# A change to a kernel

A Trainium2 kernel in raw Bass. Each change is traced through the code before it is run; then its result is given, and at the end why.

## The inputs

The reference program's inputs, by name, type and shape:

~~~text
x: float32 [2, 2048, 640]
ctx_2048: float32 [2, 154, 1024]
fside_Bx4x4_0: float32 [2, 4, 4]
L0_xattn_w_q: float32 [640, 640]
L0_xattn_w_k: float32 [1024, 640]
L0_xattn_w_v: float32 [1024, 640]
L0_xattn_w_k_ip: float32 [1024, 640]
L0_xattn_w_v_ip: float32 [1024, 640]
L0_xattn_w_out: float32 [640, 640]
L0_xattn_b_out: float32 [640]
~~~

## The kernel

This version passes the check below. Parts that the changes do not touch are left out, as marked.

~~~python
from contextlib import ExitStack
import numpy as np
import concourse.bass as bass
from concourse import mybir
F32 = mybir.dt.float32
F32R = mybir.dt.float32r
BF16 = mybir.dt.bfloat16
F16 = mybir.dt.float16
ALU = mybir.AluOpType
ACT = mybir.ActivationFunctionType
AX_X = mybir.AxisListType.X
P = 128
BATCHES, SEQ, D = 2, 2048, 640
CTX, CTX_D = 154, 1024
HEADS, DH = 20, 32
IP = 8
DUMMIES = 4
TEXT = CTX - IP
REM = TEXT - P
TAIL = REM + IP
NEG = -10000.0
SCALE = float(np.float32(1.0) / np.sqrt(np.float32(DH)))
KC = D // P
CC = CTX_D // P
GROUPS = HEADS // 4
QB = 256
# ... lines 27 to 29 left out
VW = DH + 1
V_PARTS = 3
VB = VW + DH
VALUES = VB + DH
P_SLOTS = 3
HALF = D // 2
ROW_MASK, ROW_MAX = 96, 104
# ... lines 37 to 42 stand in the diff
    (BACK, "AUX", 0), (BACK, "S", 3, 0, 0), (BACK, "S", 3, 0, 1), (FRONT, "Q", 0), (BACK, "S", 3, 1, 0),
    (BACK, "S", 3, 1, 1), (FRONT, "Q", 1), (BACK, "S", 4, 0, 0), (BACK, "S", 4, 0, 1), (BACK, "ST", 0, 2),
    (BACK, "ST", 1, 2), (BACK, "ST", 0, 0), (BACK, "S", 4, 1, 0), (BACK, "S", 4, 1, 1), (BACK, "ST", 0, 1),
    (BACK, "ST", 1, 0), (FRONT, "Q", 2), (BACK, "AUX", 1), (BACK, "ST", 2, 2), (BACK, "ST", 1, 1), (BACK, "PV", 0, 0),
    (BACK, "ST", 2, 0), (BACK, "ST", 2, 1), (BACK, "PV", 0, 1), (FRONT, "Q", 3), (BACK, "ST", 3, 0),
    (BACK, "PV", 1, 0), (BACK, "ST", 3, 2), (BACK, "ST", 3, 1), (BACK, "PV", 1, 1), (BACK, "PV", 2, 0),
    (BACK, "PV", 2, 1), (BACK, "ST", 4, 0), (BACK, "ST", 4, 1), (BACK, "PV", 3, 0), (BACK, "PV", 3, 1),
    (BACK, "ST", 4, 2), (FRONT, "Q", 4), (BACK, "PV", 4, 0), (FRONT, "S", 0, 0, 0), (BACK, "AT", 0, 0),
# ... lines 51 to 82 left out
    (BACK, "AUX", 0), (NEXT, "XIN"), (BACK, "XRES"), (BACK, "AUX", 1), (FRONT, "STK", 0), (FRONT, "STK", 1),
    (BACK, "STORE", 0), (BACK, "STORE", 1),
]
SP_FIRST = [(FRONT, "STK", 0), (NEXT, "XIN"), (FRONT, "STK", 1)]
# ... lines 87 to 99 stand in the diff
GENERAL_BANKS, ST_BANKS = 3, 3
SCORES = {"S": 1}
ST_TURN = {s[2:]: n for n, s in enumerate(s for s in STEPS if s[1] == "ST")}
ST_ALL = len(ST_TURN)
AHEAD = {NEXT: 1, FRONT: 0, BACK: -1}
def uses(stage, table):
    return sum(table.get(s[1], 0) for s in STEPS if s[0] == stage)
# ... lines 107 to 115 left out
        self.front, self.back, self.next = (stage in stages for stage in (FRONT, BACK, NEXT))
        self.batch = {FRONT: front_batch, BACK: back_batch, NEXT: None}
# ... lines 118 to 142 left out
        return max(sc for _, kind, args, _, sc in self.steps() if kind == "S" and args[0] == (SET_A, SET_B)[n][-1])
# ... lines 144 to 153 left out
def attention_kernel(nc, x, ctx, boxes, wq, wk, wv, wk_ip, wv_ip, wo, b_out,
# ... lines 155 to 158 left out
    with ExitStack() as stack:
        def sb(name, shape, dt=F32, where=stack):
            return where.enter_context(nc.sbuf_tensor(name, shape, dt))
        def sem(name):
            return stack.enter_context(nc.semaphore(name))
        ident = sb("ident", [P, P])
        with ExitStack() as setup:
            wq_raw, wo_raw = sb("wq_raw", [P, KC, D], where=setup), sb("wo_raw", [P, 2 * KC, D], where=setup)
        wq_lo = sb("wq_lo", [P, KC, D], F32R)
        wo_both = sb("wo_both", [P, 2 * KC, D], F32R)
        wo_hi, wo_lo = wo_both[:, 0:KC, :], wo_both[:, KC:2 * KC, :]
        wq_hi = sb("wq_hi", [P, KC, D], F32R)
# ... lines 171 to 176 left out
        v_tail = [sb(f"v_tail{b}", [P, GROUPS, 8 * VW]) for b in range(BATCHES)]
# ... lines 178 to 186 left out
        with ExitStack() as setup:
            with ExitStack() as first:
                ctx_main = sb("ctx_main", [P, BATCHES, CTX_D], where=first)
                ctx_rest = sb("ctx_rest", [P, CTX_D], where=first)
            w_k_ip = sb("w_k_ip", [P, CC, D], where=setup)
        q_stack = sb("q_stack", [P, HEADS, QB], F32R)
        with ExitStack() as setup:
            k_hi, k_lo = (sb(name, [P, GROUPS, BATCHES, CTX], F32R, setup) for name in ("k_hi", "k_lo"))
            v_left = sb("v_left", [P, 512], where=setup)
            rest_t = sb("rest_t", [P, CC, BATCHES * TAIL], where=setup)
            pick = sb("pick", [16, BATCHES * IP], BF16, setup)
            with ExitStack() as first:
                small = sb("small", [16, 256], where=first)
            v_rest_ip = sb("v_rest_ip", [P, GROUPS, DH], where=setup)
        aux_rows = [sb("aux_a", [16 * len(SET_A), QB], F32R), sb("aux_b", [16 * len(SET_B), QB], F32R)]
        p_lo = sb("p_lo", [P, P_SLOTS, 4, QB], F16)
        p_hi = sb("p_hi", [P, P_SLOTS, 4, QB], F16)
        p_tail = sb("p_tail", [P, P_SLOTS, QB])
        inv_den = sb("inv_den", [P, QT, 8])
        with ExitStack() as setup:
            w_kv = sb("w_kv", [P, CC, D], where=setup)
        at_hi = [sb(f"at_hi_{u}", [P, QT, P * (c1 - c0)], F32R) for u, (c0, c1) in enumerate(AT_CHUNKS)]
        at_lo = [sb(f"at_lo_{u}", [P, QT, P * (c1 - c0)], F32R) for u, (c0, c1) in enumerate(AT_CHUNKS)]
        x_res = sb("x_res", [P, QT, D])
        out_sb = sb("out_sb", [P, QT, D])
        with ExitStack() as setup:
            ctx_t = sb("ctx_t", [P, CC, BATCHES * TEXT], where=setup)
            v_rest = sb("v_rest", [P, GROUPS, 2, DH], where=setup)
        o_parts = sb("o_parts", [P, QT, 12, DH])
        attn = sb("attn", [P, QT, D])
        bias = sb("bias", [P, D])
        key_pick = sb("key_pick", [P, BATCHES * IP])
        w_v_ip = wo_raw[:, 0:CC, :]
        inside = wo_raw[0:9, CC:2 * KC, :].bitcast(BF16).rearrange("p a b -> p (a b)")[:, 0:SEQ]
        psum = stack.enter_context(nc.psum_tensor("psum", [P, 8 * 512], F32))
        bank = [psum[:, 512 * i:512 * (i + 1)] for i in range(8)]
        general, scores, scores_t = bank[0:3], bank[3:5], bank[5:8]
        product_1 = [psum[:, 512 * i:512 * i + 8 * VB].rearrange("p (e d) -> p e d", d=VB)[:, :, 0:VW]
                     for i in range(GENERAL_BANKS)]
        product_2 = [general[i][:, 0:4 * VB].rearrange("p (e d) -> p e d", d=VB)[:, :, VW:VB] for i in range(GENERAL_BANKS)]
# ... lines 227 to 231 left out
        s_wv, s_wv_ip, s_wq, s_wo, s_wk_ip = sem("wv_in"), sem("wv_ip_in"), sem("wq_in"), sem("wo_in"), sem("wk_ip_in")
        s_ones, s_bias, s_fill, s_ktail_zero = sem("ones_in"), sem("bias_in"), sem("filled"), sem("k_tail_zero")
        s_ones_all, s_ip_rows, s_ip_zero = sem("ones_copied"), sem("k_ip_rows_ready"), sem("k_ip_rows_zero")
        s_ctx_tr, s_ctx_t, s_ctx_t_act = sem("ctx_transposed"), sem("ctx_t_ready"), sem("ctx_t_ready_act")
        s_kp, s_khi, s_klo = sem("k_product"), sem("k_hi_ready"), sem("k_lo_ready")
        s_kst = [sem(f"k_stack{b}_in") for b in range(BATCHES)]
        s_vp, s_vc, s_ktail = sem("v_product"), sem("v_copied"), sem("k_tail_ready")
        s_vt = [sem(f"v_tail{b}_in") for b in range(BATCHES)]
        s_vsplit = sem("v_split")
        s_wsplit_hi, s_wsplit = sem("w_hi_ready"), sem("w_lo_ready")
        s_msk, s_cnt, s_mval = sem("mask_chain"), sem("mask_counts"), sem("mask_values")
# ... lines 243 to 251 left out
        st_ready, exp_done = sem("scores_t_ready"), sem("exp_done")
        pv_ready, recip_done, norm_done, att_done = sem("pv_ready"), sem("recip_done"), sem("normalised"), sem("attn_ready")
        at_ready, ah_done, al_done = ([sem(f"{name}_{u}") for u in range(2)]
# ... lines 255 to 261 left out
        def k_bank(g):
            return bank[{K_IP: 7, K_IP_T: 5}.get(g, 5 + g % 3)]
# ... lines 264 to 269 left out
        def _(sp):
            for b in range(BATCHES):
                sp.dma_start(ctx_main[:, b, :], ctx[b, 0:P, :]).then_inc(s_ctx[b], 16)
            for g in range(GROUPS):
                sp.dma_start(w_kv[:, :, P * g:P * (g + 1)], column_group(wk, g)).then_inc(s_wk[g], 16)
            sp.dma_start(x_in[:], x_rows[0:QB, :].rearrange("(a p) d -> p a d", p=P)).then_inc(x_loaded, 16)
            sp.wait_ge(s_ctx_tr, 2 * BATCHES + 1)
            sp.dma_start(w_k_ip[:], wk_ip.rearrange("(c p) n -> p c n", p=P)).then_inc(s_wk_ip, 16)
            sp.dma_start(wq_raw[:], wq.rearrange("(c p) n -> p c n", p=P)).then_inc(s_wq, 16)
            for g in range(GROUPS):
                sp.wait_ge(s_kp, g + 1)
                sp.dma_start(w_kv[:, :, P * g:P * (g + 1)], column_group(wv, g)).then_inc(s_wv, 16)
            def keys_to_stack(b):
                for row, src in K_PARTS:
# ... lines 284 to 303 stand in the diff
            def body(it):
                t = it.t
                if not it.back:
                    sp.wait_ge(s_klo, GROUPS + 1)
                    sp.wait_ge(stored, 16 * BATCHES)
                    keys_to_stack(0)
                for stage, kind, args, gen, sc in it.steps(SP_STEPS if it.back else SP_FIRST):
                    if kind == "AUX":
                        n = args[0]
                        sp.wait_ge(aux_freed, t * 2 - 2 + n + 1)
                        for i, g in enumerate((SET_A, SET_B)[n]):
# ... lines 315 to 326 stand in the diff
                                     ).then_inc(xr_loaded, 16)
                    if kind == "STK":
                        n = args[0]
                        groups = (SET_A, SET_B)[n]
                        g0, g1 = groups[0], groups[-1] + 1
                        sp.wait_ge(q_freed, t * GROUPS + g1)
                        if it.back:
                            sp.wait_ge(st_ready, t * ST_ALL - ST_ALL + 1 + max(ST_TURN[(g, u)] for g in groups for u in range(3)))
                        for row, part in STACK_PARTS:
                            src = q_hi if part == "hi" else q_lo
                            for j in range(4):
                                sp.dma_start(q_stack[row:row + DH, 4 * g0 + j:4 * g1:4, :].bitcast(F32),
                                             src[DH * j:DH * (j + 1), g0:g1, :].bitcast(F32)).then_inc(stack_in[n], 16)
                        src = mask_dram[:, bass.ds(t * QB, QB)].unsqueeze(1).to_broadcast([IP, 4 * len(groups), QB])
                        sp.dma_start(q_stack[ROW_MASK:ROW_MAX, 4 * g0:4 * g1, :].bitcast(F32), src
                                     ).then_inc(stack_in[n], 16)
                    if kind == "STORE":
                        qt = args[0]
# ... lines 345 to 351 stand in the diff
        def _(pool):
            nc.gpsimd.memset(inside, 1.0).then_inc(s_ones_row, 1)
            nc.gpsimd.memset(max_parts[0][:].bitcast(mybir.dt.uint32), 0).then_inc(s_fill, 1)
            for b in range(BATCHES):
                nc.gpsimd.memset(v_main[b][:, :, DH:VW], 1.0).then_inc(s_fill, 1)
# ... lines 357 to 361 left out
            for b in range(BATCHES):
                rows = slice(ROW_MASK, STACK)
# ... lines 364 to 368 left out
            for b in range(BATCHES):
                groups = slice(1 - b, GROUPS)
                nc.gpsimd.tensor_copy(v_tail[b][:, groups, :], v_tail[0][:, 0, :].unsqueeze(1).to_broadcast(
                    [P, GROUPS - 1 + b, 8 * VW])).then_inc(s_ones_all, 1)
            pool.wait_ge(s_ones_all, BATCHES)
            for b in range(BATCHES):
                pool.wait_ge(s_kst[b], 16 * 12)
                for j in range(4):
                    nc.gpsimd.tensor_copy(k_tail[b][0:STACK, j:HEADS:4, 32 * j:32 * j + TAIL],
                                          k_stack[b][0:STACK, j:HEADS:4, P:CTX].bitcast(F32)).then_inc(s_ktail, 1)
            pool.wait_ge(s_bias, 16)
            def body(it):
                t = it.t
                for stage, kind, args, gen, sc in it.steps(POOL_STEPS):
# ... lines 383 to 386 left out
                    if kind == "PV":
                        g, qt = args
                        pool.wait_ge(norm_first, t * 10 - 10 + 2 * g + qt + 1)
                        cols = attn[:, qt, P * g:P * (g + 1)].rearrange("p (h d) -> p h d", d=DH)
# ... lines 391 to 394 left out
                        nc.gpsimd.tensor_tensor(cols, cols, o_parts[:, qt, 8:12, :], ALU.add).then_inc(att_done, 1)
            iterations(pool, body)
        @block.scalar
        def _(act):
            act.dma_start(ident[:], c_ident).then_inc(s_ident, 16)
            for b in range(BATCHES):
                act.dma_start(ctx_rest[REM * b:REM * (b + 1), :], ctx[b, P:TEXT, :]).then_inc(s_ctx_rest, 16)
                o = BATCHES * REM + IP * b
                act.dma_start(ctx_rest[o:o + IP, :], ctx[b, TEXT:CTX, :]).then_inc(s_ctx_rest, 16)
            act.dma_start(small[0:8, 0:4], boxes.rearrange("b m c -> (b m) c")).then_inc(s_grid, 16)
            act.dma_start(small[0:8, 8:8 + GRID_W + GRID_H], c_grid).then_inc(s_grid, 16)
            act.dma_start(small[0:9, 128:128 + BATCHES * IP], c_pick).then_inc(s_grid, 16)
            act.dma_start(row_raw[ROW_MASK:STACK, :], c_rows).then_inc(s_row_raw, 16)
            act.dma_start(v_tail[0][:, 0, :], c_ones).then_inc(s_ones, 16)
            for b in range(BATCHES):
# ... lines 410 to 415 stand in the diff
                                     k_bank(g)[:, 0:BATCHES * TEXT].rearrange("p (b k) -> p b k", b=BATCHES),
                                     ACT.Copy, scale=SCALE).then_inc(s_khi, 1)
                if g in (2, 4):
# ... lines 419 to 424 stand in the diff
                rows = slice(32 * j, 32 * j + BATCHES * IP)
                nc.scalar.activation(k_ip_rows[rows, :, j, :], k_bank(K_IP)[rows, 0:GROUPS * DH].rearrange("p (g d) -> p g d", d=DH),
                                     ACT.Copy).then_inc(s_ip_rows, 1)
            act.wait_ge(s_kp, K_IP_T + 1)
            for b in range(BATCHES):
# ... lines 430 to 448 stand in the diff
                    if keys == "ip":
                        for j in range(4):
                            rows = slice(32 * j, 32 * j + BATCHES * IP)
                            last = nc.scalar.activation(v_rest_ip[rows, :, :].rearrange("p g d -> p (g d)"),
                                                        ps[rows, 0:GROUPS * DH], ACT.Copy)
                        last.then_inc(s_vc, 1)
                    elif keys == "rest":
                        for half in range(2):
                            rows = slice(64 * half, 64 * half + BATCHES * REM)
                            last = nc.scalar.activation(v_rest[rows, :, :, :].rearrange("p g j d -> p (g j d)"),
                                                        ps[rows, 0:2 * GROUPS * DH], ACT.Copy)
                        last.then_inc(s_vc, 1)
                    else:
                        b = 0 if keys == "batch 0" else 1
                        nc.scalar.activation(v_main[b][:, c0 // DH:c1 // DH, 0:DH],
                                             ps[:, 0:c1 - c0].rearrange("p (h d) -> p h d", d=DH), ACT.Copy).then_inc(s_vc, 1)
            def x_high(u, count, ps):
                c0, c1 = X_CHUNKS[u]
# ... lines 467 to 484 stand in the diff
                        if args[0] == 0:
                            act.wait_ge(q_ready, t * GROUPS + GROUPS)
                        x_high(args[0], t * NX + NX + args[0] + 1, bank_a)
                    if kind == "Q":
# ... lines 489 to 491 left out
                        if it.back:
                            act.wait_ge(stack_in[n], t * (16 * N_STACK_DMAS))
                        nc.scalar.activation(q_hi[:, g, :], bank_a[:, 0:QB], ACT.Copy).then_inc(qh_done, 1)
# ... lines 495 to 505 left out
                    if kind == "AT":
# ... lines 507 to 509 left out
                        nc.scalar.activation(at_hi[u][:, qt, :], scores_t[u][:, 0:P * (c1 - c0)], ACT.Copy
                                             ).then_inc(ah_done[u], 1)
            iterations(act, body)
        @block.vector
# ... lines 514 to 519 stand in the diff
            nc.vector.tensor_scalar(gy, ys, box[:, 1:2], None, ALU.is_ge).then_inc(s_msk, 1)
            dve.wait_ge(s_msk, 1)
# ... lines 522 to 537 stand in the diff
                                    gy.unsqueeze(2).to_broadcast([8, GRID_H, GRID_W]),
                                    gx.unsqueeze(1).to_broadcast([8, GRID_H, GRID_W]), ALU.mult).then_inc(s_msk, 1)
            dve.wait_ge(s_ident, 16)
            nc.vector.tensor_reduce(key_pick[:], ident[:].rearrange("p (j r) -> p r j", r=32)[:, 0:BATCHES * IP, :], AX_X, ALU.add
                                    ).then_inc(s_key_pick, 1)
            def mask_values(first, end):
                for n in range(first, end):
                    dve.wait_ge(s_cnt, n + 1)
                    if n == 4:
                        dve.wait_ge(stored, 16)
# ... lines 548 to 569 stand in the diff
                    cols = slice(P * n, P * (n + 1))
                    nc.vector.tensor_tensor(wq_lo[:, :, cols], wq_raw[:, :, cols], wq_hi[:, :, cols].bitcast(F32), ALU.subtract
                                            ).then_inc(s_wsplit, 1)
                else:
# ... lines 574 to 584 stand in the diff
                    left = v_left[:, 0:c1 - c0].rearrange("p (h d) -> p h d", d=DH)
                    done = V_PARTS * V_SPLIT_TURN[n]
                    if done:
                        dve.wait_ge(s_vsplit, done)
                    nc.vector.tensor_tensor(left, v_bank(n)[:, 0:c1 - c0].rearrange("p (h d) -> p h d", d=DH), first,
                                            ALU.subtract).then_inc(s_vsplit, 1)
                    dve.wait_ge(s_vsplit, done + 1)
                    nc.vector.tensor_copy(second, left).then_inc(s_vsplit, 1)
                    dve.wait_ge(s_vsplit, done + 2)
                    nc.vector.tensor_tensor(third, left, second, ALU.subtract).then_inc(s_vsplit, 1)
            def x_low(u, count, ps):
                c0, c1 = X_CHUNKS[u]
                dve.wait_ge(xh_done, count)
# ... lines 598 to 607 stand in the diff
                    dve.wait_ge(s_fill, 1 + BATCHES)
                for stage, kind, args, gen, sc in it.steps(DVE_STEPS):
                    if isinstance(t, int) and t == 1 and (kind, *args) in W_O_PLACES:
                        w_low(GROUPS + W_O_PLACES[(kind, *args)])
                    bank_a = general[it.general_bank(gen)]
                    if kind == "X":
                        x_low(args[0], t * NX + NX + args[0] + 1, bank_a)
                    if kind == "Q":
                        g = args[0]
                        dve.wait_ge(qh_done, t * GROUPS + g + 1)
                        nc.vector.tensor_tensor(q_lo[:, g, :], bank_a[:, 0:QB], q_hi[:, g, :].bitcast(F32),
                                                ALU.subtract).then_inc(q_freed, 1)
# ... lines 620 to 627 left out
                    if kind == "SPLIT":
# ... lines 629 to 636 left out
                        nc.vector.tensor_tensor(parts[:, :, :, 1], whole, parts[:, :, :, 0].bitcast(F32),
                                                ALU.subtract).then_inc(split_done[n], 1)
# ... lines 639 to 645 left out
                    if kind == "ST" and args[1] < 2:
                        g, u = args
                        dve.wait_ge(exp_done, t * ST_ALL - ST_ALL + ST_TURN[(g, u)] + 1)
                        nc.vector.tensor_tensor(p_lo[:, -g % P_SLOTS, 2 * u:2 * u + 2, :],
                                                scores_t[ST_TURN[(g, u)] % ST_BANKS][:].rearrange("p (h q) -> p h q", h=2),
                                                p_hi[:, -g % P_SLOTS, 2 * u:2 * u + 2, :], ALU.subtract).then_inc(p_split, 1)
                    if kind == "PV":
# ... lines 653 to 655 left out
                        nc.vector.reciprocal(inv_den[:, qt, :], product_1[it.general_bank(gen)][:, :, DH]).then_inc(recip_done, 1)
# ... lines 657 to 665 left out
                    if kind == "AT":
# ... lines 667 to 669 left out
                        nc.vector.tensor_tensor(at_lo[u][:, qt, :], scores_t[u][:, 0:P * (c1 - c0)],
                                                at_hi[u][:, qt, :].bitcast(F32), ALU.subtract).then_inc(al_done[u], 1)
                    if kind == "O":
                        qt, half = args
                        if (qt, half) == (0, 0):
                            dve.wait_ge(xr_ready, t + 0)
                        dve.wait_ge(o_ready, t * 4 - 4 + 2 * qt + half + 1)
# ... lines 677 to 684 stand in the diff
            pe.wait_ge(s_ident, 16)
            for b in range(BATCHES):
                pe.wait_ge(s_ctx[b], 16)
                for half in range(2):
                    for c in range(4):
                        last = nc.tensor.transpose(bank[2 * b + half][:, P * c:P * (c + 1)],
                                                   ctx_main[:, b, P * (4 * half + c):P * (4 * half + c + 1)], ident[:])
                    last.then_inc(s_ctx_tr, 1)
            pe.wait_ge(s_ctx_rest, 16 * 4)
            n = BATCHES * TAIL
            for c in range(CC):
                last = nc.tensor.transpose(bank[4][:, n * c:n * (c + 1)], ctx_rest[0:n, P * c:P * (c + 1)], ident[0:n, 0:n])
            last.then_inc(s_ctx_tr, 1)
            pe.wait_ge(s_ctx_t, BATCHES + 1)
            pe.wait_ge(s_ctx_t_act, BATCHES)
            text = BATCHES * TEXT
            for g in range(GROUPS):
                pe.wait_ge(s_wk[g], 16)
                if g >= 3:
                    pe.wait_ge(s_klo, g - 2)
                ps = k_bank(g)
                for c in range(CC):
                    last = nc.tensor.matmul(ps[:, 0:text], w_kv[:, c, P * g:P * (g + 1)], ctx_t[:, c, :],
                                            start=(c == 0), stop=(c == CC - 1))
                last.then_inc(s_kp, 1)
# ... lines 710 to 717 left out
            pe.wait_ge(s_ctx_t, BATCHES + 2)
            pe.wait_ge(s_wk_ip, 16)
            pe.wait_ge(s_klo, 3)
            heads = w_k_ip[:].rearrange("p c (g j d) -> p c g j d", j=4, d=DH)
            for c in range(CC):
                for j in range(4):
                    last = nc.tensor.matmul(k_bank(K_IP)[32 * j:32 * j + BATCHES * IP, 0:GROUPS * DH],
                                            rest_t[:, c, BATCHES * REM:], heads[:, c, :, j, :],
                                            start=(c == 0), stop=(c == CC - 1))
            last.then_inc(s_kp, 1)
            pe.wait_ge(s_key_pick, 1)
            pe.wait_ge(s_klo, 4)
            pe.wait_ge(s_ip_rows, 4)
            for g in range(GROUPS):
                n = BATCHES * IP
                last = nc.tensor.matmul(k_bank(K_IP_T)[:, n * g:n * (g + 1)], k_ip_rows[:, g, :, :].rearrange("p j d -> p (j d)"),
                                        key_pick[:], start=True, stop=True)
            last.then_inc(s_kp, 1)
            def make_values(units):
                for n, first, end in units:
                    keys, c0, c1 = V_UNITS[n]
                    if (n, first) == (0, 0):
# ... lines 740 to 750 stand in the diff
                        begin, stop = c == 0, c == CC - 1
                        if keys == "ip":
                            heads = w_v_ip.rearrange("p c (g j d) -> p c g j d", j=4, d=DH)
                            for j in range(4):
                                last = nc.tensor.matmul(ps[32 * j:32 * j + BATCHES * IP, 0:GROUPS * DH],
                                                        rest_t[:, c, BATCHES * REM:], heads[:, c, :, j, :], start=begin, stop=stop)
                        elif keys == "rest":
                            heads = w_kv[:].rearrange("p c (g j d) -> p c g j d", j=2, d=2 * DH)
                            for half in range(2):
                                last = nc.tensor.matmul(ps[64 * half:64 * half + BATCHES * REM, 0:2 * GROUPS * DH],
                                                        rest_t[:, c, 0:BATCHES * REM], heads[:, c, :, half, :],
                                                        start=begin, stop=stop)
                        else:
                            b = 0 if keys == "batch 0" else 1
                            last = nc.tensor.matmul(ps[:, 0:c1 - c0], ctx_t[:, c, TEXT * b:TEXT * b + P], w_kv[:, c, c0:c1],
                                                    start=begin, stop=stop)
                    if end == CC:
                        last.then_inc(s_vp, 1)
            def transpose_x(u, ps):
                c0, c1 = X_CHUNKS[u]
                for c in range(c0, c1):
                    for qt in range(QT):
                        at = (c - c0) * QB + qt * P
                        last = nc.tensor.transpose(ps[:, at:at + P], x_in[:, qt, P * c:P * (c + 1)], ident[:])
                last.then_inc(xt_ready, 1)
# ... lines 776 to 779 left out
            def free_general(it, gen):
                kind, args, blocks = it.user_before(gen)
                blocks = it.t + blocks
                if kind == "X":
                    pe.wait_ge(x_freed, blocks * NX + args[0] + 1)
# ... lines 785 to 798 left out
            def split_product(ps, lhs_hi, lhs_lo, rhs_hi, rhs_lo):
                terms = [(l, r, c) for c in range(KC) for l, r in ((lhs_hi, rhs_hi), (lhs_lo, rhs_hi), (lhs_hi, rhs_lo))]
                for i, (l, r, c) in enumerate(terms):
                    last = nc.tensor.matmul(ps, l(c), r(c), start=(i == 0), stop=(i == len(terms) - 1))
                return last
            def body(it):
                t = it.t
                if not it.back:
                    pe.wait_ge(s_rows, BATCHES)
                if it.back and it.batch[FRONT] != it.batch[BACK]:
                    pe.wait_ge(s_kst[1], 16 * 12)
                    pe.wait_ge(s_vsplit, 4 * V_PARTS)
# ... lines 811 to 818 stand in the diff
                    bank_a = general[it.general_bank(gen)]
                    if kind == "X":
                        if args[0] == 0:
# ... lines 822 to 824 left out
                    if kind == "Q":
                        g = args[0]
                        if g == 0:
                            pe.wait_ge(x_freed, t * NX + NX)
# ... lines 829 to 831 left out
                        cols = slice(P * g, P * (g + 1))
# ... lines 833 to 835 left out
                    if kind == "S":
# ... lines 837 to 843 left out
                        for i in range(2):
                            h = 4 * g + 2 * pair + i
                            last = nc.tensor.matmul(scores[sc % 2][:, i * CTX:(i + 1) * CTX],
                                                    q_stack[0:ROW_MAX, h, P * qt:P * (qt + 1)],
                                                    k_stack[batch][0:ROW_MAX, h, :], start=True, stop=True)
                        last.then_inc(s_ready, 1)
                    if kind == "AUX":
# ... lines 851 to 853 left out
                        for qt in range(QT):
                            last = nc.tensor.transpose(bank_a[0:max_cols[n], P * qt:P * (qt + 1)],
                                                       max_parts[n][:, qt, :].bitcast(F32), ident[:])
                        last.then_inc(aux_ready, 1)
                    if kind == "ST":
# ... lines 859 to 867 left out
                        if u < 2:
                            for i in range(2):
                                h = 4 * g + 2 * u + i
                                last = nc.tensor.matmul(ps[:, QB * i:QB * (i + 1)], k_stack[batch][0:STACK, h, 0:P],
                                                        q_stack[0:STACK, h, :], start=True, stop=True)
                        else:
                            for i in range(4):
                                h = 4 * g + i
                                last = nc.tensor.matmul(ps[:, 0:QB], k_tail[batch][0:STACK, h, :],
                                                        q_stack[0:STACK, h, :], start=(i == 0), stop=(i == 3))
                        last.then_inc(st_ready, 1)
                    if kind == "PV":
                        g, qt = args
                        if isinstance(t, int) and t == 1 and (g, qt) == (0, 0):
                            pe.wait_ge(s_vt[0], 16 * 8)
                            pe.wait_ge(s_vsplit, 2 * V_PARTS)
# ... lines 884 to 890 left out
                        for j in range(4):
# ... lines 892 to 896 left out
                            last = nc.tensor.matmul(bank_a[:, VB * j:VB * (j + 1)], lo, values[:, 0:VB],
                                                    start=False, stop=(j == 3))
                        last.then_inc(pv_ready, 1)
                    if kind == "AT":
# ... lines 901 to 907 left out
                        for c in range(c0, c1):
                            last = nc.tensor.transpose(scores_t[u][:, P * (c - c0):P * (c - c0 + 1)],
                                                       attn[:, qt, P * c:P * (c + 1)], ident[:])
                        last.then_inc(at_ready[u], 1)
                    if kind == "O":
# ... lines 913 to 919 left out
                        cols = slice(HALF * half, HALF * (half + 1))
                        def chunk(parts, c):
                            return parts[0][:, qt, P * c:P * (c + 1)] if c < AT_CHUNKS[0][1] else parts[1][:, qt, :]
                        split_product(bank_a[:, 0:HALF], lambda c: chunk(at_hi, c), lambda c: chunk(at_lo, c),
# ... lines 924 to 930 stand in the diff
def shape_constants():
    grid = np.zeros((8, GRID_W + GRID_H), np.float32)
    grid[:, :GRID_W] = np.linspace(0.0, 1.0, GRID_W, dtype=np.float32)
    grid[:, GRID_W:] = np.linspace(0.0, 1.0, GRID_H, dtype=np.float32)
    rows = np.zeros((STACK - ROW_MASK, 4, CTX), np.float32)
    for r in range(IP):
        rows[r, :, TEXT + r] = 1.0
# ... lines 938 to 958 left out
    args = [nc.dram_tensor(name, a.shape, mybir.dt.from_np(a.dtype), kind="ExternalInput").ap()
            for name, a in arrays.items()]
# ... lines 961 to 964 left out
~~~

## The check

Each version is built for the chip and then run in the instruction-level simulator with its race detector on. The run must end, and the outputs must be finite and agree with the reference within bounds. A version can fail by a data race, a semaphore race, a deadlock, NaN or inf, wrong values, a read of memory that it has not written, or a refusal by the build. The simulator fills memory that was never written with NaN and refuses most reads of bytes that still belong to an earlier tile.

## Change 1, to the kernel above

~~~diff
--- before.py
+++ after.py
@@ -37,6 +37,7 @@
 STACK = 120
 GRID_W, GRID_H = 64, 32
 SET_A, SET_B = (0, 1, 2), (3, 4)
+W_Q_PLACES = {3: (0, 1), 4: (2, 3, 4)}
 K_IP, K_IP_T = GROUPS, GROUPS + 1
 FRONT, BACK, NEXT = "front", "back", "next"
 STEPS = [
@@ -87,13 +88,15 @@
 X_CHUNKS = ((0, 2), (2, 4), (4, 5))
 NX = len(X_CHUNKS)
 AT_CHUNKS = ((0, 4), (4, 5))
-V_UNITS = [("batch 0", 0, 512), ("batch 0", 512, D), ("rest", 0, D), ("batch 1", 0, 512), ("batch 1", 512, D), ("ip", 0, D)]
-V_SPLIT_TURN = {0: 0, 1: 1, 3: 2, 4: 3}
+V_UNITS = [("batch 0", 0, 512), ("batch 0", 512, D), ("rest", 0, D), ("ip", 0, D), ("batch 1", 0, 512), ("batch 1", 512, D)]
+V_SPLIT_TURN = {0: 0, 1: 1, 4: 2, 5: 3}
 V_PLACES = {
-    ("S", 0, 0, 0): ((0, 0, 8), (1, 0, 8)), ("S", 0, 1, 0): ((2, 0, 4),), ("S", 1, 0, 0): ((2, 4, 8),),
-    ("S", 1, 0, 1): ((3, 0, 3),), ("S", 1, 1, 0): ((3, 3, 6),), ("S", 1, 1, 1): ((3, 6, 8),),
-    ("S", 2, 0, 0): ((4, 0, 8),), ("S", 2, 1, 0): ((5, 0, 8),),
+    (0, "S", 0, 0, 0): ((0, 0, 8), (1, 0, 8)), (0, "S", 0, 1, 0): ((2, 0, 4),), (0, "S", 1, 0, 0): ((2, 4, 8),),
+    (0, "S", 1, 1, 0): ((3, 0, 8),), (1, "S", 3, 0, 0): ((4, 0, 4),), (1, "S", 3, 1, 0): ((4, 4, 8),),
+    (1, "S", 4, 0, 0): ((5, 0, 8),),
 }
+V_COPY_PLACES = {(0, "S", 0, 0, 0): (0, 1), (0, "S", 1, 0, 0): (2,), (0, "S", 1, 1, 0): (3,), (1, "Q", 1): (4,), (1, "ST", 0, 2): (5,)}
+V_SPLIT_PLACES = {(0, "S", 0, 0, 0): (0, 1), (1, "S", 4, 0, 0): (4,), (1, "S", 4, 0, 1): (5,)}
 W_O_PLACES = {("ST", 2, 0): 0, ("ST", 2, 1): 1, ("ST", 3, 0): 2, ("ST", 3, 1): 3, ("ST", 4, 0): 4}
 COUNTS = {0: (0, 3), 1: (3, 4), 3: (4, 7), 4: (7, 8)}
 GENERAL = {"X": 1, "Q": 1, "AUX": 1, "PV": 1, "O": 1}
@@ -284,20 +287,24 @@
                     for j in range(4):
                         sp.dma_start(k_stack[b][row:row + DH, j:HEADS:4, :].bitcast(F32),
                                      src[DH * j:DH * (j + 1), :, b, :].bitcast(F32)).then_inc(s_kst[b], 16)
-            def rest_of_setup():
+            def fill_tails(b):
+                for j in range(4):
+                    r = 32 * j
+                    rows = 64 * (j // 2) + REM * b
+                    sp.dma_start(v_tail[b][r:r + REM, :, VW * j:VW * j + DH], v_rest[rows:rows + REM, :, j % 2, :]
+                                 ).then_inc(s_vt[b], 16)
+                    sp.dma_start(v_tail[b][r + REM:r + TAIL, :, VW * (4 + j):VW * (4 + j) + DH],
+                                 v_rest_ip[r + IP * b:r + IP * (b + 1), :, :]).then_inc(s_vt[b], 16)
+            def before_aux():
                 keys_to_stack(1)
-                sp.wait_ge(s_vp, len(V_UNITS))
+                sp.wait_ge(s_vp, 4)
                 sp.dma_start(wo_raw[:, KC:2 * KC, :], wo.rearrange("(c p) n -> p c n", p=P)).then_inc(s_wo, 16)
                 sp.wait_ge(s_ones_all, BATCHES)
-                sp.wait_ge(s_vc, len(V_UNITS))
-                for b in range(BATCHES):
-                    for j in range(4):
-                        r = 32 * j
-                        rows = 64 * (j // 2) + REM * b
-                        sp.dma_start(v_tail[b][r:r + REM, :, VW * j:VW * j + DH], v_rest[rows:rows + REM, :, j % 2, :]
-                                     ).then_inc(s_vt[b], 16)
-                        sp.dma_start(v_tail[b][r + REM:r + TAIL, :, VW * (4 + j):VW * (4 + j) + DH],
-                                     v_rest_ip[r + IP * b:r + IP * (b + 1), :, :]).then_inc(s_vt[b], 16)
+                sp.wait_ge(s_vc, 4)
+                fill_tails(0)
+            def after_aux():
+                fill_tails(1)
+                sp.wait_ge(s_vp, len(V_UNITS))
                 sp.wait_ge(s_vt[0], 16 * 8)
                 sp.wait_ge(s_vt[1], 16 * 8)
                 sp.dma_start(bias[:], b_out.rearrange("(a n) -> a n", a=1).to_broadcast([P, D])).then_inc(s_bias, 16)
@@ -315,12 +322,14 @@
                             src = aux_rows[n][16 * i:16 * (i + 1), :].bitcast(F32).unsqueeze(1).to_broadcast([16, 4, QB])
                             sp.dma_start(q_stack[ROW_MAX:STACK, 4 * g:4 * g + 4, :].bitcast(F32), src
                                          ).then_inc(aux_in[n], 16)
+                        if isinstance(t, int) and t == 1 and n == 0:
+                            after_aux()
                     if kind == "XIN":
-                        if not it.back:
-                            sp.dma_start(w_v_ip, wv_ip.rearrange("(c p) n -> p c n", p=P)).then_inc(s_wv_ip, 16)
                         sp.wait_ge(xt_ready, t * NX + NX)
                         sp.dma_start(x_in[:], x_rows[bass.ds(t * QB + QB, QB), :].rearrange("(a p) d -> p a d", p=P)
                                      ).then_inc(x_loaded, 16)
+                        if not it.back:
+                            sp.dma_start(w_v_ip, wv_ip.rearrange("(c p) n -> p c n", p=P)).then_inc(s_wv_ip, 16)
                     if kind == "XRES":
                         sp.wait_ge(stored, t * 16 * QT)
                         sp.dma_start(x_res[:], x_rows[bass.ds(t * QB - QB, QB), :].rearrange("(a p) d -> p a d", p=P)
@@ -345,7 +354,7 @@
                         sp.wait_ge(out_done, t * 4 - 4 + 2 * qt + 2)
                         sp.dma_start(out_rows[bass.ds(t * QB - QB + qt * P, P), :], out_sb[:, qt, :]).then_inc(stored, 16)
                 if not it.back:
-                    rest_of_setup()
+                    before_aux()
             iterations(sp, body)
             sp.wait_ge(stored, 16 * (BATCHES + QT * BLOCKS))
         @block.gpsimd
@@ -410,6 +419,15 @@
                 act.wait_ge(s_ctx_tr, 2 * b + 1)
                 nc.scalar.activation(ctx_t[:, 0:4, b * TEXT:b * TEXT + P],
                                      bank[2 * b][:].rearrange("p (c k) -> p c k", c=4), ACT.Copy).then_inc(s_ctx_t_act, 1)
+            def w_high(n):
+                if n < GROUPS:
+                    cols = slice(P * n, P * (n + 1))
+                    act.wait_ge(s_wq, 16)
+                    nc.scalar.activation(wq_hi[:, :, cols], wq_raw[:, :, cols], ACT.Copy).then_inc(s_wsplit_hi, 1)
+                else:
+                    c = n - GROUPS
+                    act.wait_ge(s_wo, 16)
+                    nc.scalar.activation(wo_hi[:, c, :], wo_raw[:, KC + c, :], ACT.Copy).then_inc(s_wsplit_hi, 1)
             for g in range(GROUPS):
                 act.wait_ge(s_kp, g + 1)
                 nc.scalar.activation(k_hi[:, g, :, 0:TEXT],
@@ -419,6 +437,8 @@
                     b = 0 if g == 2 else 1
                     act.wait_ge(s_mval, 4 * (b + 1))
                     act.dma_start(mask_dram[:, b * SEQ:(b + 1) * SEQ], mask[:]).then_inc(stored, 16)
+                for n in W_Q_PLACES.get(g, ()):
+                    w_high(n)
             act.wait_ge(s_ip_zero, 1)
             act.wait_ge(s_kp, K_IP + 1)
             for j in range(4):
@@ -430,19 +450,8 @@
                 nc.scalar.activation(k_hi[:, :, b, TEXT:CTX],
                                      k_bank(K_IP_T)[:, 0:GROUPS * BATCHES * IP].rearrange("p (g b k) -> p g b k", g=GROUPS, b=BATCHES)[:, :, b, :],
                                      ACT.Copy, scale=SCALE).then_inc(s_khi, 1)
-            def w_high(n):
-                if n < GROUPS:
-                    cols = slice(P * n, P * (n + 1))
-                    act.wait_ge(s_wq, 16)
-                    nc.scalar.activation(wq_hi[:, :, cols], wq_raw[:, :, cols], ACT.Copy).then_inc(s_wsplit_hi, 1)
-                else:
-                    c = n - GROUPS
-                    act.wait_ge(s_wo, 16)
-                    nc.scalar.activation(wo_hi[:, c, :], wo_raw[:, KC + c, :], ACT.Copy).then_inc(s_wsplit_hi, 1)
             def copy_values(units):
-                for n, _, end in units:
-                    if end < CC:
-                        continue
+                for n in units:
                     keys, c0, c1 = V_UNITS[n]
                     act.wait_ge(s_vp, n + 1)
                     ps = v_bank(n)
@@ -467,18 +476,16 @@
                 act.wait_ge(xt_ready, count)
                 nc.scalar.activation(xt_hi[:, c0:c1, :].rearrange("p c q -> p (c q)"), ps[:, 0:(c1 - c0) * QB], ACT.Copy
                                      ).then_inc(xh_done, 1)
-            for n in range(GROUPS):
-                w_high(n)
-                if n < NX:
-                    x_high(n, n + 1, general[n])
+            for u in range(NX):
+                x_high(u, u + 1, general[u])
             def body(it):
                 t = it.t
                 if not it.back:
                     act.wait_ge(s_fill, 1 + BATCHES)
                 for stage, kind, args, gen, sc in it.steps(ACT_STEPS if it.back else STEPS):
                     bank_a = general[it.general_bank(gen)]
-                    if not it.back:
-                        copy_values(V_PLACES.get((kind, *args), ()))
+                    if isinstance(t, int):
+                        copy_values(V_COPY_PLACES.get((t, kind, *args), ()))
                     if isinstance(t, int) and t == 1 and (kind, *args) in W_O_PLACES:
                         w_high(GROUPS + W_O_PLACES[(kind, *args)])
                     if kind == "X":
@@ -514,6 +521,16 @@
         def _(dve):
             box, xs, ys = small[0:8, 0:4], small[0:8, 8:8 + GRID_W], small[0:8, 8 + GRID_W:8 + GRID_W + GRID_H]
             gx, gy = small[0:8, 144:144 + GRID_W], small[0:8, 208:208 + GRID_H]
+            for b in range(BATCHES):
+                dve.wait_ge(s_ctx_tr, 2 * b + 2)
+                nc.vector.tensor_copy(ctx_t[:, 4:8, b * TEXT:b * TEXT + P],
+                                      bank[2 * b + 1][:].rearrange("p (c k) -> p c k", c=4)).then_inc(s_ctx_t, 1)
+            dve.wait_ge(s_ctx_tr, 5)
+            rest = bank[4][:, 0:CC * BATCHES * TAIL].rearrange("p (c k) -> p c k", c=CC)
+            for b in range(BATCHES):
+                last = nc.vector.tensor_copy(ctx_t[:, :, b * TEXT + P:(b + 1) * TEXT], rest[:, :, b * REM:(b + 1) * REM])
+            last.then_inc(s_ctx_t, 1)
+            nc.vector.tensor_copy(rest_t[:], rest).then_inc(s_ctx_t, 1)
             dve.wait_ge(s_grid, 48)
             nc.vector.tensor_copy(pick[0:9, :], small[0:9, 128:128 + BATCHES * IP])
             nc.vector.tensor_scalar(gx, xs, box[:, 0:1], None, ALU.is_ge)
@@ -522,16 +539,6 @@
             nc.vector.scalar_tensor_tensor(out=gx, in0=xs, scalar=box[:, 2:3], in1=gx, op0=ALU.is_le, op1=ALU.mult)
             nc.vector.scalar_tensor_tensor(out=gy, in0=ys, scalar=box[:, 3:4], in1=gy, op0=ALU.is_le, op1=ALU.mult
                                            ).then_inc(s_msk, 1)
-            for b in range(BATCHES):
-                dve.wait_ge(s_ctx_tr, 2 * b + 2)
-                nc.vector.tensor_copy(ctx_t[:, 4:8, b * TEXT:b * TEXT + P],
-                                      bank[2 * b + 1][:].rearrange("p (c k) -> p c k", c=4)).then_inc(s_ctx_t, 1)
-            dve.wait_ge(s_ctx_tr, 5)
-            rest = bank[4][:, 0:CC * BATCHES * TAIL].rearrange("p (c k) -> p c k", c=CC)
-            for b in range(BATCHES):
-                last = nc.vector.tensor_copy(ctx_t[:, :, b * TEXT + P:(b + 1) * TEXT], rest[:, :, b * REM:(b + 1) * REM])
-            last.then_inc(s_ctx_t, 1)
-            nc.vector.tensor_copy(rest_t[:], rest).then_inc(s_ctx_t, 1)
             dve.wait_ge(s_ones_row, 1)
             dve.wait_ge(s_msk, 2)
             nc.vector.tensor_tensor(inside[0:8, :].rearrange("p (y x) -> p y x", x=GRID_W),
@@ -548,22 +555,6 @@
                     c = n % 4
                     nc.vector.tensor_scalar(mask[:, 512 * c:512 * (c + 1)], bank[2 + n % 3][0:IP, :], -1.0, -NEG,
                                             ALU.max, ALU.mult).then_inc(s_mval, 1)
-            for g in range(GROUPS):
-                dve.wait_ge(s_khi, g + 1)
-                for b in range(BATCHES):
-                    last = nc.vector.scalar_tensor_tensor(
-                        out=k_lo[:, g, b, 0:TEXT], in0=k_bank(g)[:, b * TEXT:(b + 1) * TEXT], scalar=SCALE,
-                        in1=k_hi[:, g, b, 0:TEXT].bitcast(F32), op0=ALU.mult, op1=ALU.subtract)
-                last.then_inc(s_klo, 1)
-                if g in COUNTS:
-                    mask_values(*COUNTS[g])
-            dve.wait_ge(s_khi, GROUPS + BATCHES)
-            for b in range(BATCHES):
-                last = nc.vector.scalar_tensor_tensor(
-                    out=k_lo[:, :, b, TEXT:CTX],
-                    in0=k_bank(K_IP_T)[:, 0:GROUPS * BATCHES * IP].rearrange("p (g b k) -> p g b k", g=GROUPS, b=BATCHES)[:, :, b, :],
-                    scalar=SCALE, in1=k_hi[:, :, b, TEXT:CTX].bitcast(F32), op0=ALU.mult, op1=ALU.subtract)
-            last.then_inc(s_klo, 1)
             def w_low(n):
                 dve.wait_ge(s_wsplit_hi, n + 1)
                 if n < GROUPS:
@@ -574,11 +565,27 @@
                     c = n - GROUPS
                     nc.vector.tensor_tensor(wo_lo[:, c, :], wo_raw[:, KC + c, :], wo_hi[:, c, :].bitcast(F32), ALU.subtract
                                             ).then_inc(s_wsplit, 1)
+            for g in range(GROUPS):
+                dve.wait_ge(s_khi, g + 1)
+                for b in range(BATCHES):
+                    last = nc.vector.scalar_tensor_tensor(
+                        out=k_lo[:, g, b, 0:TEXT], in0=k_bank(g)[:, b * TEXT:(b + 1) * TEXT], scalar=SCALE,
+                        in1=k_hi[:, g, b, 0:TEXT].bitcast(F32), op0=ALU.mult, op1=ALU.subtract)
+                last.then_inc(s_klo, 1)
+                if g in COUNTS:
+                    mask_values(*COUNTS[g])
+                for n in W_Q_PLACES.get(g, ()):
+                    w_low(n)
+            dve.wait_ge(s_khi, GROUPS + BATCHES)
+            for b in range(BATCHES):
+                last = nc.vector.scalar_tensor_tensor(
+                    out=k_lo[:, :, b, TEXT:CTX],
+                    in0=k_bank(K_IP_T)[:, 0:GROUPS * BATCHES * IP].rearrange("p (g b k) -> p g b k", g=GROUPS, b=BATCHES)[:, :, b, :],
+                    scalar=SCALE, in1=k_hi[:, :, b, TEXT:CTX].bitcast(F32), op0=ALU.mult, op1=ALU.subtract)
+            last.then_inc(s_klo, 1)
             def split_values(units):
-                for n, _, end in units:
+                for n in units:
                     keys, c0, c1 = V_UNITS[n]
-                    if keys in ("ip", "rest") or end < CC:
-                        continue
                     dve.wait_ge(s_vc, n + 1)
                     first, second, third = (v_main[0 if keys == "batch 0" else 1][:, c0 // DH:c1 // DH, c:c + DH]
                                             for c in (0, VW, VB))
@@ -598,10 +605,8 @@
                 nc.vector.tensor_tensor(xt_lo[:, c0:c1, :].rearrange("p c q -> p (c q)"), ps[:, 0:(c1 - c0) * QB],
                                         xt_hi[:, c0:c1, :].bitcast(F32).rearrange("p c q -> p (c q)"),
                                         ALU.subtract).then_inc(x_freed, 1)
-            for n in range(GROUPS):
-                w_low(n)
-                if n < NX:
-                    x_low(n, n + 1, general[n])
+            for u in range(NX):
+                x_low(u, u + 1, general[u])
             def body(it):
                 t = it.t
                 if not it.back:
@@ -677,8 +682,8 @@
                         cols = slice(HALF * half, HALF * (half + 1))
                         nc.vector.tensor_tensor(out_sb[:, qt, cols], bank_a[:, 0:HALF], x_res[:, qt, cols], ALU.add
                                                 ).then_inc(out_done, 1)
-                    if not it.back:
-                        split_values(V_PLACES.get((kind, *args), ()))
+                    if isinstance(t, int):
+                        split_values(V_SPLIT_PLACES.get((t, kind, *args), ()))
             iterations(dve, body)
         @block.tensor
         def _(pe):
@@ -740,11 +745,11 @@
                         pe.wait_ge(s_wv, 16 * GROUPS)
                         pe.wait_ge(s_klo, GROUPS + 1)
                     if (n, first) == (3, 0):
+                        pe.wait_ge(s_wv_ip, 16)
                         pe.wait_ge(s_vsplit, 1)
                     if (n, first) == (4, 0):
                         pe.wait_ge(s_vsplit, V_PARTS + 1)
                     if (n, first) == (5, 0):
-                        pe.wait_ge(s_wv_ip, 16)
                         pe.wait_ge(s_vc, 3)
                     ps = v_bank(n)
                     for c in range(first, end):
@@ -811,8 +816,11 @@
                     pe.wait_ge(s_vt[1], 16 * 8)
                     pe.wait_ge(s_ktail, 4 * BATCHES)
                 for stage, kind, args, gen, sc in it.steps():
+                    if isinstance(t, int):
+                        make_values(V_PLACES.get((t, kind, *args), ()))
+                        if t == 1 and (kind, *args) == ("ST", 0, 2):
+                            pe.wait_ge(s_vsplit, 4 * V_PARTS)
                     if not it.back:
-                        make_values(V_PLACES.get((kind, *args), ()))
                         if (kind, *args) == ("S", 0, 0, 0):
                             pe.wait_ge(s_kst[0], 16 * 12)
                     batch = it.batch[stage]
@@ -924,7 +932,6 @@
                                       lambda c: wo_hi[:, c, cols], lambda c: wo_lo[:, c, cols]).then_inc(o_ready, 1)
                 if not it.back:
                     pe.wait_ge(s_ktail, 4)
-                    pe.wait_ge(s_vc, len(V_UNITS))
             iterations(pe, body)
 _INS = ["x", "ctx_2048", "fside_Bx4x4_0", "L0_xattn_w_q", "L0_xattn_w_k", "L0_xattn_w_v",
         "L0_xattn_w_k_ip", "L0_xattn_w_v_ip", "L0_xattn_w_out", "L0_xattn_b_out"]
~~~

### Trace

1. Hunks, in the diff's order.
- Constants: new `W_Q_PLACES`; units renumbered so "ip" is unit 3 and batch 1 is units 4 and 5; places gain a block number; separate copy and split tables.
- SP setup tail: `rest_of_setup` becomes `before_aux` (end of t=0) and `after_aux` (t=1, after AUX 0), with `fill_tails(b)`; touches `v_tail`, `v_rest`, `v_rest_ip`, `wo_raw`, `bias`, s_vp, s_vc, s_vt.
- SP XIN: the `w_v_ip` load moves behind the x_in load.
- ACT: `w_high` moves into the K loop; `copy_values` is keyed by block.
- DVE: ctx_t copies move before the mask work; `w_low` moves into the K loop; `split_values` is keyed by block.
- PE: s_wv_ip is awaited at unit 3; units 4 and 5 run at t=1; new `pe.wait_ge(s_vsplit, 4 * V_PARTS)` at ST(0,2); the wait for `s_vc` at the end of t=0 goes.

2. Early wq split. `wq_raw` (12,800 B) lies under `wq_lo`, because the setup stack closes before `wq_lo` is allocated. `w_low(n)` overwrites its own columns in place, after `dve.wait_ge(s_wsplit_hi, n + 1)`. `w_high` of other n reads other columns. Cycle check: ACT g=3 does k_hi and w_high 0,1. DVE g=3 does k_lo, masks 4..6 and w_low 0,1. ACT g=4 waits s_mval 8, and DVE masks (7,8) come before w_low 2..4. No wait points back, and `s_wq` needs only the s_ctx_tr wait on SP. Closed.

3. Does moving the ctx_t copies disturb `small` or the mask chain? s_ctx_t still reaches 4 in the same order. `dve.wait_ge(s_msk, 1)` and `dve.wait_ge(s_msk, 2)` still stand before the dependent operations. The copies need only PE transposes, which need only loads. Nothing there.

4. `w_v_ip` = wo_raw chunks 0..7; `inside` is chunks 8..9; the wo load covers chunks 5..9. The wo load overwrites w_v_ip bytes, so unit 3 must be finished: `sp.wait_ge(s_vp, 4)` counts units 0..3, and unit 3 is "ip". PE waits `s_wv_ip` at S(1,1,0) of t=0. SP reaches that load after STK 0 (q_freed 3) and xt_ready 3, both earlier on PE. No deadlock.

5. Value banks. `v_bank` is left out. The waits (unit 3 on s_vsplit 1, unit 4 on V_PARTS+1 = 4, unit 5 on s_vc 3) fit a period of three: unit 0's subtract is s_vsplit 1, unit 1's is 4, unit 2's copy is s_vc 3. At t=1 these would be scores_t banks. The first ST sits behind s_vsplit 12, which implies s_vc 6, so no ST write meets a value still being read.

6. Cycle around that wait at t=1? PE makes unit 4 at S(3,0,0) and S(3,1,0); ACT copies it at Q 1 (s_vp 5); DVE splits at S(4,0,0) with done = 6. PE makes unit 5 at S(4,0,0); ACT copies it on entering ST(0,2), before its own exp; DVE splits at the end of S(4,0,1) with done = 9, reaching 12. PE then passes ST(0,2). This closes if ACT_STEPS and DVE_STEPS, left out, keep that order. SP's `sp.wait_ge(s_vp, len(V_UNITS))` follows the AUX 0 transfers, and PE needs nothing later from SP before S(4,0,0).

7. Lifetimes of the overlaid setup tensors, counted from the start of k_hi, in bytes per partition. k_hi 0..6160, k_lo 6176..12336, v_left 12352..14400, rest_t (8·52·4) ..16064, pick ..16096, v_rest_ip (5·32·4 = 640) 16096..16736. The setup stack closes, so the same start gives aux_a 0..1024, aux_b ..2048, p_lo (6144) ..8192, p_hi ..14336, p_tail (3·256·4 = 3072) 14336..17408.

8. `v_left` is now used at t=1. It lies under p_hi slot 2 and 64 bytes of p_tail slot 0. The exps come after ST(0,2), which waits s_vsplit 12. Closed by that line. w_kv (20,480 B) lies under at_hi, at_lo, x_res and out_sb. XRES on SP follows the s_vp 6 wait if SP_STEPS keeps AUX 0 before it, and AT follows ST(0,2). ctx_t and v_rest lie under o_parts, attn and bias. The bias load follows s_vp 6 and both s_vt waits. Closed.

9. `v_rest_ip` at 16096..16736 lies under p_tail: slot 1 is 15360..16384 and slot 2 is 16384..17408. Its last readers are the DMAs `v_rest_ip[r + IP * b:r + IP * (b + 1), :, :]` in `fill_tails`, which finish when s_vt[b] reaches 128. Who orders the first p_tail writes behind those reads?

10. Before the change, SP waited `s_vt[0]` and `s_vt[1]` in t=0, then issued the AUX transfers of t=1. An ST that waits aux_in therefore stood behind both fills. Now `before_aux` issues `fill_tails(0)` with no wait, t=1 AUX 0 issues its aux_in[0] transfers, and only then does `after_aux` issue `fill_tails(1)` and wait for s_vt. aux_in[0] no longer carries either fill. The Trainium skill's page on DMA says DMAs through the same engine are not ordered in completion; only the completion semaphore orders them, so queue order does not rescue `fill_tails(0)`.

11. The p_tail writes: ST(0,2), then at once ST(1,2). By the p_lo indexing `-g % P_SLOTS`, g=1 takes slot 2, which shares 16384..16736 with v_rest_ip; slot 1 would share 16096..16384. The exp writing it waits on PE's ST(1,2). The printed wait there is s_vsplit 12, whose chain is s_vp, s_vc and DVE splits of units 4 and 5; none comes from a fill. The printed s_vt waits on PE are `pe.wait_ge(s_vt[0], 16 * 8)` at PV(0,0), after ST(1,2) in STEPS, and s_vt[1] at the batch change. SP's s_bias goes to Pool. So the exp of ST(1,2) and the DMA reads of v_rest_ip have no printed order, for b=0 and b=1 alike.

12. Could a left-out line order them? PE's ST head (859 to 867) and ACT's ST lines (495 to 505) are not shown. They are untouched by the change, and in the earlier order the SP waits served, so nothing printed points to an s_vt wait there. The k_hi reads under aux_rows also depend on lines left out, so this stays a reservation.

13. Does a race on v_tail[1] follow? PE reads it only after s_vt[1] at the batch change. The ones fill is awaited by `s_ones_all`. Nothing more.

14. Weighing: deadlock and value paths close on the printed lines. The one open place is v_rest_ip, read by the fill DMAs while the exp of ST(1,2) writes p_tail over the same bytes. The removed order was the pair of s_vt waits ahead of the AUX transfers. A race detector would see this whatever the timing, unless an unseen ST line waits for s_vt. The forecast is a data race.

Verdict before the run: it fails with a data race (chance of passing: 27 in 100).

### Result

The version failed with a data race.

~~~text
RaceCondition: Single-core race (core 0)
WRITE(p_tail) without proper synchronization with prior op READ(v_rest_ip) that updates v_tail1_in to 32, but this WRITE only waited on v_tail1_in >= 0. The prior op is SDMA packets on HWDGE queue of SP (qSPDynamicHW) engines 0,1,2,3,4,5,6,7 (#80 on engine 0).
Prior Instruction I-147 :  SP DMACopy out=[dt.float32@v_tail1_set+23892:[[1320, 8], [264, 5], [1, 32]]] in=[dt.float32@v_rest_ip_set+1280:[[160, 8], [32, 5], [1, 32]]] queue=qSPDynamicHW mode=Copy oob_is_err=True cce_op=AluOpType.bypass single_packet=False ant_dge_precooked=False  update:S[v_tail1_in]+=16
Current Instruction I-998 : ACT Activation wait:S[scores_t_ready]>=2 out=[dt.float32@p_tail_set+512:[[768, 128], [1, 256]]] in=[dt.float32@psum_set+3072:[[4096, 128], [1, 256]], 0, 1, 0] func=ActivationFunctionType.Exp  update:S[exp_done]++1
~~~

## Trying a fix

Step 11 found it: WRITE(p_tail) at offset 512 is slot 2, the exp of ST(1,2) behind scores_t_ready 2. I-147, second DMA of fill_tails(1), brings v_tail1_in to 32. Waiting for both full counts at PE's ST(0,2) precedes every p_tail score.

~~~diff
--- before.py
+++ after.py
@@ -820,4 +820,6 @@
                         make_values(V_PLACES.get((t, kind, *args), ()))
                         if t == 1 and (kind, *args) == ("ST", 0, 2):
+                            for b in range(BATCHES):
+                                pe.wait_ge(s_vt[b], 16 * 8)
                             pe.wait_ge(s_vsplit, 4 * V_PARTS)
                     if not it.back:
~~~

Each fill issues eight DMAs of 16, so both counts reach 128. The exp then inherits the waits through scores_t_ready, and PV and AT work over v_rest also follows. SP issues fill_tails(1) right after AUX 0 without needing a later PE step, if SP_STEPS likely starts with AUX 0, so no cycle is expected. A further overlay race later in block 1, hidden by this stop, is the main remaining risk. Chance of passing: 83 in 100.

The patched version passed the check.

The run confirms that waits at ST(0,2) suffice for the check; the patched version was not run on a chip. It cures the fault, and gives up the overlap of both fills with PE's work from ST(0,2) on. The message names only `v_tail1_in`; the `s_vt[0]` wait, not tested alone, may be more order than needed. Issuing `fill_tails(1)` before the AUX 0 transfers is another place, not tried; it would rest on ST's left-out wait for `aux_in`. The start of `SP_STEPS` was a guess. The clause on PV and AT work over `v_rest` does not hold: counted from the start of `ctx_t`, `v_rest` is bytes 9344..10624, which lie wholly under `bias` at 8192..10752, and SP's own `s_vt` waits order the bias load behind both fills.

## Why change 1 failed

The passing kernel waited for both `s_vt` semaphores in `rest_of_setup`, before block 1's AUX transfers. ST reads their rows in `q_stack[0:STACK]`, so its left-out wait lines very likely await them.

The deciding rule is in the code and the message: an engine write over bytes that a DMA reads must be ordered behind those reads, and here nothing did so for `fill_tails(1)`. The Trainium skill's DMA page says only the full increment shows the transfer is over, so on a chip the Exp could corrupt the tail values (not run).

The trace in hindsight. The forecast was right, and by the cause reported. Steps 9 to 11 decided it: the overlay, ST(1,2), and no printed `s_vt` wait in its chain. The last clause of step 10 is not supported, nor, for the reads of `fill_tails(0)`, is its sentence that `aux_in[0]` carries neither fill. The hazard is on the DMA's read side, and within one ring a later packet's write comes after an earlier packet's read. The AUX 0 transfers follow `fill_tails(0)` on SP's queue, so an ST that awaits `aux_in[0]` would stand behind those reads wherever both DMAs use the same engines.

Step 5 rested on `v_bank`, which is left out, and step 6 on `ACT_STEPS` and `DVE_STEPS`. Step 12's doubt is settled for b = 1: no unseen line before that Exp supplies a wait on `v_tail1_in`. The message names only the b = 1 read, whose DMA is issued after the AUX 0 transfers; the b = 0 race that step 11 also states is not shown by any run, since the patched version waits for both fills. Step 12's reservation about `aux_rows` over the keys is settled for the simulator only, since the patched version passes with those lines and overlays unchanged.

To carry over. When a setup DMA on SP's queue, or the wait on its completion, moves past a point that later engine work depends on, list the buffers overlaid on the DMA's source and find for each new engine writer what orders it behind that DMA's reads: its full completion count, or that of a later transfer on the same queue that is ordered after those reads on every ring they use.
